# A change to a kernel

A Trainium2 kernel in Tile for eight cores. Each change is traced through the code before it is run; then its result is given, and at the end why.

## The inputs

The reference program's inputs, by name, type and shape, before any split over the cores:

~~~text
x: bfloat16 [2708, 128]
adj: bfloat16 [2708, 2708]
L0_gnn_W: bfloat16 [128, 128]
L0_gnn_b: bfloat16 [128]
L1_gnn_Wq: bfloat16 [1024, 128]
L1_gnn_Wk: bfloat16 [1024, 128]
L1_gnn_Wv: bfloat16 [1024, 128]
L1_gnn_Wo: bfloat16 [128, 1024]
L2_gnn_W_n: bfloat16 [128, 128]
L2_gnn_b_n: bfloat16 [128]
L2_gnn_W_c: bfloat16 [128, 128]
L2_gnn_b_c: bfloat16 [128]
L2_gnn_gamma: bfloat16 [128]
L2_gnn_beta: bfloat16 [128]
L3_gnn_weight: bfloat16 [128, 128]
L3_gnn_bias: bfloat16 [128]
L3_gnn_w1: bfloat16 [128, 256]
L3_gnn_b1: bfloat16 [128]
~~~

## The kernel

This version passes the check below. Parts that the changes do not touch are left out, as marked.

~~~python
import numpy as np
import concourse.bass as bass
import concourse.tile as tile
from concourse import mybir
BF = mybir.dt.bfloat16
F32 = mybir.dt.float32
AF = mybir.ActivationFunctionType
OP = mybir.AluOpType
AX = mybir.AxisListType
PSUM = bass.MemoryType.PSUM
# ... lines 11 to 22 stand in the diff
    return 677 * (k // 2) + 339 * (k % 2) + 113 * t
def cw(k, t):
    return 112 if (k % 2 == 1 and t == 2) else 113
def input_shard_spec():
    return {}
def kernel(tc, ins, outs):
    nc = tc.nc
    out = outs[0]
    x, adj = ins["x"], ins["adj"]
    ident_d = nc.inline_tensor(np.eye(128, dtype=np.float32), name="ident_c")
    mt = np.zeros((8, 128, 4), np.float32)
    for c in range(8):
        mt[c, :, 0] = c % 2
        mt[c, :, 1] = 1 - c % 2
        mt[c, :, 2] = 1.0
        if c % 2:
# ... lines 39 to 46 stand in the diff
    why = "the core index is below 8"
    own = nc.s_assert_within((pid >> 1) * 677 + half * 339, 0, 2370, skip_runtime_bounds_check_because=why)
    shr = nc.s_assert_within((pid >> 1) * 677 + 338, 0, 2369, skip_runtime_bounds_check_because=why)
    def load_own(eng, tl, src):
        eng.dma_start(out=tl[:, 0:2, :], in_=src[bass.ds(own, 226), :].rearrange("(t p) d -> p t d", p=113))
        eng.dma_start(out=tl[0:112, 2, :], in_=src[bass.ds(own + 226, 112), :])
        eng.dma_start(out=tl[112:113, 2, :], in_=src[bass.ds(shr, 1), :])
    def layernorm(pool, src, P, T, outt, eps):
        st = pool.tile([P, T, 6], F32, name="ln_st")
        mv = pool.tile([P, T, 2], F32, name="ln_mv")
        rs = pool.tile([P, T], F32, name="ln_rs")
        for t in range(T):
            nc.vector.bn_stats(out=st[:, t, :], in_=src[:, t, :])
            nc.vector.bn_aggr(out=mv[:, t, :], in_=st[:, t, :])
        nc.scalar.activation(out=rs[:], in_=mv[:, :, 1], func=AF.Ln, bias=eps[:P])
        nc.scalar.activation(out=rs[:], in_=rs[:], func=AF.Exp, scale=-0.5)
        for t in range(T):
            nc.vector.tensor_scalar(out=outt[:, t, :], in0=src[:, t, :], scalar1=mv[:, t, 0:1],
                                    scalar2=rs[:, t:t + 1], op0=OP.subtract, op1=OP.mult)
    with tc.tile_pool(name="glob", bufs=1) as G:
        identf = G.tile([128, 128], F32, name="identf")
        ident = G.tile([128, 128], BF, name="ident")
        mk = G.tile([128, 4], F32, name="mk")
        eps = G.tile([128, 1], F32, name="eps")
        x1 = G.tile([113, 3, 128], F32, name="x1")
        nc.sync.dma_start(out=identf[:], in_=ident_d[:])
        nc.sync.dma_start(out=mk[:], in_=mask_d[bass.ds(pid, 1), :, :].rearrange("a p c -> p (a c)"))
# ... lines 74 to 80 stand in the diff
                    tc.tile_pool(name="sap2", bufs=1, space=PSUM) as PA:
                xa = S.tile([128, NT, 128], BF, name="xa")
                nc.vector.memset(xa[:, 21, :], 0.0)
                nc.sync.dma_start(out=xa[:, 0:21, :], in_=x[0:2688, :].rearrange("(t p) d -> p t d", p=128))
                nc.sync.dma_start(out=xa[0:20, 21, :], in_=x[2688:2708, :])
                xo = S.tile([113, 3, 128], BF, name="xo")
                load_own(nc.sync, xo, x)
                W0 = S.tile([128, 128], BF, name="W0")
                nc.sync.dma_start(out=W0[:], in_=ins["L0_gnn_W"][:, :])
                b0 = S.tile([1, 128], BF, name="b0")
                nc.sync.dma_start(out=b0[:], in_=ins["L0_gnn_b"][None, :])
                one1 = S.tile([1, 128], BF, name="one1")
                nc.vector.memset(one1[:], 1.0)
# ... lines 94 to 101 stand in the diff
                        nc.sync.dma_start(out=at[0:113, :], in_=adj[bass.ds(own + 113 * t, 113), :])
                    else:
# ... lines 104 to 110 stand in the diff
                            nc.tensor.transpose(ps[:mw, m - a, :113], at[0:113, m * 128:m * 128 + mw], ident[0:113, 0:113])
                        nc.vector.tensor_copy(out=adjTo[:mw, a:b, t * 113:(t + 1) * 113], in_=ps[:mw, 0:b - a, :113])
                for i in range(NT):
                    nw = tw(i)
# ... lines 115 to 126 stand in the diff
                h0T = S.tile([128, NT, 128], BF, name="h0T")
                for a in range(0, NT, 8):
                    b = min(a + 8, NT)
                    ps = PT.tile([128, 8, 128], BF, name="tp", tag="tp")
                    for m in range(a, b):
                        nc.tensor.transpose(ps[:, m - a, :], h0[:, m, :], ident[:])
                    nc.vector.tensor_scalar(out=h0T[:, a:b, :], in0=ps[:, 0:b - a, :], scalar1=0.0, scalar2=None, op0=OP.max)
                dis = S.tile([128, NT], F32, name="dis")
# ... lines 135 to 154 left out
                for t in range(3):
                    ps = PA.tile([113, 128], F32, name="l0", tag="l0")
                    for m in range(NT):
                        mw = tw(m)
                        nc.tensor.matmul(ps[:], lhsT=adjTo[:mw, m, t * 113:(t + 1) * 113], rhs=fcs[:mw, m, :],
                                         start=m == 0, stop=m == NT - 1)
                    nc.vector.scalar_tensor_tensor(out=x1[:, t, :], in0=ps[:], scalar=diso[:, t:t + 1], in1=xo[:, t, :],
                                                   op0=OP.mult, op1=OP.add)
                h1 = S.tile([113, 3, 128], BF, name="h1")
                layernorm(S, x1, 113, 3, h1, eps)
                ps = PT.tile([128, 8, 128], BF, name="tp", tag="tp")
                for t in range(3):
                    nc.tensor.transpose(ps[:, t, 0:113], h1[:, t, :], ident[0:113, 0:113])
# ... lines 168 to 176 stand in the diff
                    nc.vector.tensor_scalar(out=hA[:], in0=h1T[:], scalar1=mk[:, 1:2], scalar2=None, op0=OP.mult)
                    nc.vector.scalar_tensor_tensor(out=hA[:, 1:339], in0=h1T[:, 0:338], scalar=mk[:, 0:1], in1=hA[:, 1:339],
                                                   op0=OP.mult, op1=OP.add)
                    nc.vector.scalar_tensor_tensor(out=hA[:, 0:1], in0=h1T[:, 338:339], scalar=mk[:, 0:1], in1=hA[:, 0:1],
                                                   op0=OP.mult, op1=OP.add)
# ... lines 182 to 184 left out
                    def load_w(nm):
# ... lines 186 to 193 left out
                    wv = S.tile([128, 1024], BF, name="wv", tag="wv")
                    nc.vector.tensor_copy(out=wv[:].rearrange("p (b c) -> p b c", b=8), in_=ps[:])
                    vn = S.tile([113, 3, 1024], BF, name="vn")
                    for t in range(3):
                        for s in range(2):
                            ps = PQ.tile([128, 512], F32, name="qp", tag="qp")
                            nc.tensor.matmul(ps[:113, :], lhsT=hX[s][:, t * 113:(t + 1) * 113], rhs=wv[:, s * 512:(s + 1) * 512],
                                             start=True, stop=True)
# ... lines 202 to 216 stand in the diff
                            ps = PQ.tile([128, 512], F32, name="qp", tag="qp")
                            for c in range(c0, c0 + n):
                                for g in range(4):
                                    nc.tensor.matmul(ps[32 * g:32 * g + 32, (c - c0) * WIN:(c - c0 + 1) * WIN],
                                                     lhsT=wp[:, c, :], rhs=hX[c // 64][:, RG[g]:RG[g] + WIN],
                                                     start=True, stop=True)
                            src = ps[:, 0:n * WIN].rearrange("p (c r) -> p c r", r=WIN)
                            if i % 2:
# ... lines 225 to 230 stand in the diff
                    for b in range(16):
                        ps = PQ.tile([128, 8, 128], BF, name="tq", tag="tq")
                        for c in range(8):
                            cc = b * 8 + c
                            nc.tensor.transpose(ps[0:8, c, :], wo[:, cc * 8:cc * 8 + 8], ident[:])
                        wob = S.tile([8, 8, 128], BF, name="wob", tag="wv")
                        nc.vector.tensor_copy(out=wob[:], in_=ps[0:8, :, :])
                        nc.sync.dma_start(out=wod[:, b * 8:(b + 1) * 8, :], in_=wob[:])
                with tc.tile_pool(name="pe", bufs=4) as EP, tc.tile_pool(name="po", bufs=2) as OPL, \
                        tc.tile_pool(name="ps", bufs=2, space=PSUM) as PS, tc.tile_pool(name="pacc", bufs=1, space=PSUM) as PC:
                    accs = []
                    for i in range(2):
                        a_ = PC.tile([128, 339], F32, name=f"acc{i}")
# ... lines 244 to 279 stand in the diff
                for t in range(3):
                    w = cw(k, t)
# ... lines 282 to 289 stand in the diff
                wt = S.tile([128, cols // 128, 128], BF, name="wt_" + nm)
                for b in range(cols // 128):
                    ps = pool.tile([128, 128], BF, name="tw", tag="tw")
                    nc.tensor.transpose(ps[:], w[:, b * 128:(b + 1) * 128], ident[:])
                    nc.vector.tensor_copy(out=wt[:, b, :], in_=ps[:])
                return wt
            def load_col(nm):
                v = S.tile([128, 1], BF, name="v_" + nm)
                nc.sync.dma_start(out=v[:], in_=ins[nm][:].unsqueeze(1))
                vf = S.tile([128, 1], F32, name="f_" + nm)
                nc.vector.tensor_copy(out=vf[:], in_=v[:])
                return vf
            mine = S.tile([128, 384], BF, name="mine")
            nc.gpsimd.memset(mine[:], 0.0)
            xm = S.tile([113, 3, 128], F32, name="xm")
            nc.vector.tensor_copy(out=xm[:, 0:2, :], in_=x1[:, 0:2, :])
            nc.vector.tensor_scalar(out=xm[:, 2, :], in0=x1[:, 2, :], scalar1=mk[0:113, 2:3], scalar2=None, op0=OP.mult)
            with tc.tile_pool(name="op", bufs=1) as OS, tc.tile_pool(name="opp", bufs=1, space=PSUM) as PO:
                OT = OS.tile([128, WIN * 128], BF, name="OT")
                WT = OS.tile([128, 128, 128], BF, name="WT")
                nc.vector.memset(OT[:], 0.0)
# ... lines 311 to 317 stand in the diff
                nc.vector.memset(yA[:], 0.0)
                nc.vector.memset(yB[:], 0.0)
                for s, yy in ((0, yA), (1, yB)):
                    pg = [PO.tile([128, WIN], F32, name=f"pg{g}", tag=f"pg{g}") for g in range(4)]
                    for c in range(64):
# ... lines 323 to 328 left out
                nc.vector.scalar_tensor_tensor(out=yT[:], in0=yA[:, 0:339], scalar=mk[:, 1:2], in1=yB[:, 0:339], op0=OP.mult, op1=OP.add)
                nc.vector.scalar_tensor_tensor(out=yT[:, 0:338], in0=yA[:, 1:339], scalar=mk[:, 0:1], in1=yT[:, 0:338], op0=OP.mult, op1=OP.add)
                nc.vector.scalar_tensor_tensor(out=yT[:, 338:339], in0=yA[:, 0:1], scalar=mk[:, 0:1], in1=yT[:, 338:339], op0=OP.mult, op1=OP.add)
                for t in range(3):
                    ps = PO.tile([113, 128], F32, name="yt", tag="yt")
                    nc.tensor.transpose(ps[:], yT[:, t * 113:(t + 1) * 113], identf[:])
                    nc.vector.tensor_tensor(out=mine[0:113, t * 128:(t + 1) * 128], in0=ps[:], in1=xm[:, t, :], op=OP.add)
            def allgather(dst, src):
                with tc.collective(replica_groups=GROUPS, shared_outs=[dst[:]], sems=1) as cc:
                    (recv,) = cc.sems
                    cc.remote_dma_broadcast_einops(dst[:], src[:], remote_sem=recv, repeat="R p f -> S p R f")
                    cc.wait_inc(recv, 16, acquire=[dst[:]])
            zall = S.tile([128, 8, 384], BF, name="zall")
            allgather(zall, mine)
            zp = zall[:].rearrange("p (u s) f -> p u s f", s=2)
            nc.vector.scalar_tensor_tensor(out=zp[96:113, :, 0, 256:384], in0=zp[96:113, :, 1, 256:384], scalar=mk[96:113, 3:4],
                                           in1=zp[96:113, :, 0, 256:384], op0=OP.mult, op1=OP.add)
            zt = zall[0:113].rearrange("p k (t f) -> p (k t) f", t=3)
            h2 = S.tile([113, 24, 128], BF, name="h2")
            gT = S.tile([128, 339], BF, name="gT")
            gall = S.tile([128, 8, 339], BF, name="gall")
# ... lines 350 to 363 stand in the diff
                agg = L.tile([113, 3, 128], BF, name="agg")
                aggT = L.tile([128, 339], BF, name="aggT")
                WnT = load_t("L2_gnn_W_n", 128, PT)
                WcT = load_t("L2_gnn_W_c", 128, PT)
                for t in range(3):
                    ps = PT.tile([113, 128], F32, name="ag", tag="mm")
                    for kt in range(24):
                        w = cw(kt // 3, kt % 3)
                        nc.tensor.matmul(ps[:], lhsT=adjc[0:w, kt, t * 113:(t + 1) * 113], rhs=h2[0:w, kt, :],
                                         start=kt == 0, stop=kt == 23)
                    nc.vector.tensor_scalar(out=agg[:, t, :], in0=ps[:], scalar1=ideg[:, t:t + 1], scalar2=None, op0=OP.mult)
                    pt = PT.tile([128, 128], BF, name="tw", tag="tw")
                    nc.tensor.transpose(pt[:, 0:113], agg[:, t, :], ident[0:113, 0:113])
                    nc.vector.tensor_copy(out=aggT[:, t * 113:(t + 1) * 113], in_=pt[:, 0:113])
                ps = PT.tile([128, 512], F32, name="mm", tag="mm")
# ... lines 379 to 381 left out
                for kt in range(24):
                    w, c0 = cw(kt // 3, kt % 3), cs(kt // 3, kt % 3)
                    pt = PT.tile([128, 2, 128], BF, name="t2", tag="t2")
# ... lines 385 to 394 left out
                for k in range(8):
                    w, c0 = 339 - k % 2, cs(k, 0)
                    ps = PT.tile([128, 512], F32, name="mm", tag="mm")
                    nc.tensor.matmul(ps[:, 0:w], lhsT=WcT[:, 0, :], rhs=h2T[:, c0:c0 + w], start=True, stop=True)
                    nc.vector.scalar_tensor_tensor(out=hp[:, c0:c0 + w], in0=ps[:, 0:w], scalar=bsum[:], in1=gall[:, k, 0:w],
                                                   op0=OP.add, op1=OP.add)
                    nc.vector.bn_stats(out=st[:, k, :], in_=hp[:, c0:c0 + w])
                nc.vector.bn_aggr(out=mv[:], in_=st[:])
                rs = L.tile([128, 1], F32, name="rs")
                sh = L.tile([128, 1], F32, name="sh")
                nc.scalar.activation(out=rs[:], in_=mv[:, 1:2], func=AF.Ln, bias=eps[:])
                nc.scalar.activation(out=rs[:], in_=rs[:], func=AF.Exp, scale=-0.5)
                nc.vector.tensor_tensor(out=rs[:], in0=rs[:], in1=gam[:], op=OP.mult)
                nc.vector.tensor_tensor(out=sh[:], in0=mv[:, 0:1], in1=rs[:], op=OP.mult)
# ... lines 409 to 442 stand in the diff
            nc.sync.dma_start(out=b3[:], in_=ins["L3_gnn_bias"][None, :])
            one3 = S.tile([1, 128], BF, name="one3")
# ... lines 445 to 491 stand in the diff
                    nc.sync.dma_start(out=out[r0:r0 + 339, :].rearrange("(t p) d -> p t d", p=113), in_=res[:, 3 * k:3 * k + 3, :])
                else:
                    nc.sync.dma_start(out=out[r0:r0 + 226, :].rearrange("(t p) d -> p t d", p=113), in_=res[:, 3 * k:3 * k + 2, :])
                    nc.sync.dma_start(out=out[r0 + 226:r0 + 338, :], in_=res[0:112, 3 * k + 2, :])
~~~

## The check

Each version is built for the chip and then run in the instruction-level simulator with its race detector on. The run must end, and the outputs must be finite and agree with the reference within bounds. A version can fail by a data race, a semaphore race, a deadlock, NaN or inf, wrong values, a read of memory that it has not written, or a refusal by the build. The simulator fills memory that was never written with NaN and refuses most reads of bytes that still belong to an earlier tile. Tile gives a tile its slot at its first write; tiles of one tag take their slots in the order in which the code first writes them, while other ready work may be reordered; a deadlock over slots is found when the kernel is built.

## Change 1, to the kernel above

~~~diff
--- before.py
+++ after.py
@@ -11,12 +11,30 @@
 N, D = 2708, 128
 NT = 22
 NH = 16
-HALF = 1354
+CH = 452
+HALF = 3 * CH
+N0 = [0, N - HALF]
 RG = [0, 84, 169, 253]
 WIN = 86
 GROUPS = [list(range(8))]
-QW = [339, 339, 338, 338]
-QO = [0, 339, 678, 1016]
+TAIL0 = N - 32
+GRP = [7] * 16 + [8] * 2
+KT = []
+for _q, _n in enumerate(GRP):
+    KT += [(_q, _h) for _h in range(1 if _n == 7 else 2)]
+NK = len(KT)
+def subset_tables():
+    m = np.zeros((128, NK, 128), np.float32)
+    mc = np.zeros((128, NK, 128), np.float32)
+    wn = np.zeros((128, NK), np.float32)
+    f0 = np.concatenate([[0], np.cumsum(GRP)])
+    for kt, (q, h) in enumerate(KT):
+        for r in range(128):
+            bits = [(r >> b) & 1 for b in range(7)] + ([h] if GRP[q] == 8 else [])
+            for b, v in enumerate(bits):
+                (m if v else mc)[f0[q] + b, kt, r] = 1.0
+            wn[r, kt] = GRP[q] - sum(bits)
+    return m, mc, wn
 def tw(i):
     return 128 if i < 21 else 20
 def cs(k, t):
@@ -39,8 +57,18 @@
             mt[c, 112, 2] = 0.0
         mt[c, 112, 3] = 1.0
     mask_d = nc.inline_tensor(mt, name="mask_c")
+    m_, mc_, wn_ = subset_tables()
+    bft = mybir.dt.np(BF)
+    subs_d = nc.inline_tensor(m_.reshape(128, NK * 128).astype(bft), name="subs_c")
+    subc_d = nc.inline_tensor(mc_.reshape(128, NK * 128).astype(bft), name="subc_c")
+    wn_d = nc.inline_tensor(wn_, name="wn_c")
+    tl = np.zeros((128, 16), np.float32)
+    tl[np.arange(128) % 32 >= 12, 8:] = 1.0
+    tail_d = nc.inline_tensor(tl, name="tail_c")
     vd = nc.dram_tensor("vd", [339 * 1024], BF)
-    od = nc.dram_tensor("od", [4, 8, WIN * 128], BF)
+    qd = nc.dram_tensor("qd", [8, NH * N], BF)
+    kd = nc.dram_tensor("kd", [8, NH * N], BF)
+    od = nc.dram_tensor("od", [8, NH * N], BF)
     wod = nc.dram_tensor("wod", [8, 128, 128], BF)
     pid = nc.sync.partition_id()
     half = pid & 1
@@ -74,7 +102,7 @@
         nc.vector.memset(eps[:], 1e-5)
         nc.vector.tensor_copy(out=ident[:], in_=identf[:])
         with tc.tile_pool(name="attn", bufs=1) as A:
-            expA = A.tile([128, NT, N], BF, name="expA")
+            expA = A.tile([128, 22, N], BF, name="expA")
             h1T = A.tile([128, 339], BF, name="h1T")
             with tc.tile_pool(name="sa", bufs=1) as S, tc.tile_pool(name="sab", bufs=3) as SB, \
                     tc.tile_pool(name="sap", bufs=2, space=PSUM) as PT, \
@@ -94,8 +122,8 @@
                 dall = S.tile([128, NT], F32, name="dall")
                 down = S.tile([113, 3], F32, name="down")
                 nc.vector.memset(dall[:], 1.0)
-                adjTo = S.tile([128, NT, 339], BF, name="adjTo")
-                CH = [(0, 8), (8, 16), (16, 21), (21, 22)]
+                adjTo = G.tile([128, NT, 339], BF, name="adjTo")
+                TCH = [(0, 8), (8, 16), (16, 21), (21, 22)]
                 for t in range(3):
                     at = SB.tile([128, N], BF, name="at", tag="at")
                     if t < 2:
@@ -104,7 +132,7 @@
                         nc.sync.dma_start(out=at[0:112, :], in_=adj[bass.ds(own + 226, 112), :])
                         nc.sync.dma_start(out=at[112:113, :], in_=adj[bass.ds(shr, 1), :])
                     nc.vector.tensor_reduce(out=down[:, t:t + 1], in_=at[0:113, :], axis=AX.X, op=OP.add)
-                    for a, b in CH:
+                    for a, b in TCH:
                         ps = PT.tile([128, 8, 128], BF, name="tp", tag="tp")
                         mw = tw(a)
                         for m in range(a, b):
@@ -115,12 +143,15 @@
                     at = SB.tile([128, N], BF, name="at", tag="at")
                     nc.sync.dma_start(out=at[:nw, :], in_=adj[i * 128:i * 128 + nw, :])
                     nc.vector.tensor_reduce(out=dall[:nw, i:i + 1], in_=at[:nw, :], axis=AX.X, op=OP.add)
-                    for a, b in CH:
+                    for a, b in ((0, 8), (8, 16), (16, 22)):
                         ps = PT.tile([128, 8, 128], BF, name="tp", tag="tp")
-                        mw = tw(a)
                         for m in range(a, b):
-                            nc.tensor.transpose(ps[:mw, m - a, :nw], at[:nw, m * 128:m * 128 + mw], ident[:nw, :nw])
-                        nc.scalar.activation(out=expA[:mw, a:b, i * 128:i * 128 + nw], in_=ps[:mw, 0:b - a, :nw],
+                            if m < 21:
+                                nc.tensor.transpose(ps[:, m - a, :nw], at[:nw, m * 128:m * 128 + 128], ident[:nw, :nw])
+                            else:
+                                for c in range(4):
+                                    nc.tensor.transpose(ps[32 * c:32 * c + 32, m - a, :nw], at[:nw, TAIL0:N], ident[:nw, :nw])
+                        nc.scalar.activation(out=expA[:, a:b, i * 128:i * 128 + nw], in_=ps[:, 0:b - a, :nw],
                                              func=AF.Exp, scale=2.0)
                 h0 = S.tile([128, NT, 128], BF, name="h0")
                 layernorm(S, xa, 128, NT, h0, eps)
@@ -168,9 +199,10 @@
                 nc.vector.tensor_scalar(out=h1T[:].rearrange("p (t c) -> p t c", t=3), in0=ps[:, 0:3, 0:113],
                                         scalar1=0.0, scalar2=None, op0=OP.max)
             with tc.tile_pool(name="qkv", bufs=1) as Q:
-                qT = Q.tile([128, WIN * 128], BF, name="qT")
-                kT = Q.tile([128, WIN * 128], BF, name="kT")
-                va = Q.tile([128, NH, NT, 16], BF, name="va")
+                va = Q.tile([128, NH, 21, 16], BF, name="va")
+                vt = Q.tile([128, 4, 16], BF, name="vt")
+                kts = Q.tile([128, 4, 4, 32], BF, name="kts")
+                ks = [Q.tile([128, N], BF, name=f"ks{a}") for a in range(4)]
                 with tc.tile_pool(name="pq", bufs=1) as S, tc.tile_pool(name="pqp", bufs=2, space=PSUM) as PQ:
                     hA = S.tile([128, 339], BF, name="hA")
                     hB = S.tile([128, 339], BF, name="hB")
@@ -202,15 +234,23 @@
                             nc.scalar.copy(out=vn[:, t, s * 512:(s + 1) * 512], in_=ps[:113, :])
                     nc.sync.dma_start(out=vd[:].rearrange("(t p c) -> p t c", t=3, p=113), in_=vn[:])
                     nc.gpsimd.memset(va[:], 1.0)
+                    nc.gpsimd.memset(kts[:], 0.0)
+                    for a in range(4):
+                        nc.gpsimd.memset(ks[a][:], 0.0)
+                    tlf = S.tile([128, 16], F32, name="tlf")
+                    nc.sync.dma_start(out=tlf[:], in_=tail_d[:, :])
+                    nc.vector.tensor_copy(out=vt[:], in_=tlf[:].unsqueeze(1).to_broadcast([128, 4, 16]))
                     for hh in range(NH):
                         o = hh * N * 8
-                        nc.sync.dma_start(out=va[:, hh, 0:21, 0:8], in_=vd[o:o + 21504].rearrange("(m p h) -> p m h", p=128, h=8))
-                        nc.sync.dma_start(out=va[0:20, hh, 21, 0:8], in_=vd[o + 21504:o + 21664].rearrange("(p h) -> p h", h=8))
-                    for nm, dst in (("L1_gnn_Wq", qT), ("L1_gnn_Wk", kT)):
+                        nc.sync.dma_start(out=va[:, hh, :, 0:8], in_=vd[o:o + 21504].rearrange("(m p h) -> p m h", p=128, h=8))
+                        p0 = 32 * (hh % 4) + 12
+                        nc.sync.dma_start(out=vt[p0:p0 + 20, hh // 4, 0:8], in_=vd[o + 21504:o + 21664].rearrange("(p h) -> p h", h=8))
+                    for nm, dd in (("L1_gnn_Wq", qd), ("L1_gnn_Wk", kd)):
                         ps = load_w(nm)
                         wp = S.tile([128, 128, 32], BF, name="wp", tag="wp")
                         nc.gpsimd.memset(wp[:], 0.0)
                         nc.vector.tensor_copy(out=wp[:, :, 0:8], in_=ps[:].rearrange("p b (c h) -> p (b c) h", h=8))
+                        dst = S.tile([128, WIN * 128], BF, name="qk", tag="qk")
                         dv = dst[:].rearrange("p (r c) -> p c r", c=128)
                         for i, c0 in enumerate(range(0, 128, 5)):
                             n = min(5, 128 - c0)
@@ -225,6 +265,14 @@
                                 nc.scalar.copy(out=dv[:, c0:c0 + n, :], in_=src)
                             else:
                                 nc.vector.tensor_copy(out=dv[:, c0:c0 + n, :], in_=src)
+                        for g in range(4):
+                            lo = 4 * g * N - RG[g] * 128
+                            nc.sync.dma_start(out=dd[:, 4 * g * N:4 * (g + 1) * N], in_=dst[32 * g:32 * g + 8, lo:lo + 4 * N])
+                    for b in range(4):
+                        for a in range(4):
+                            for c in range(3):
+                                o = (4 * b + a) * N
+                                nc.sync.dma_start(out=kts[32 * c + 8 * a:32 * c + 8 * a + 8, b, a, :], in_=kd[:, o + TAIL0:o + N])
                     wo = S.tile([128, 1024], BF, name="wo", tag="wld")
                     nc.sync.dma_start(out=wo[:, 0:512], in_=ins["L1_gnn_Wo"][:, bass.ds(half * 512, 512)])
                     nc.sync.dma_start(out=wo[:, 512:1024], in_=ins["L1_gnn_Wo"][:, bass.ds(512 - half * 512, 512)])
@@ -244,36 +292,58 @@
                         nc.vector.memset(a_[:], 1.0)
                         accs.append(a_)
                     it = 0
-                    for j4 in range(4):
-                        for g in range(4):
-                            hh = 4 * g + j4
-                            lt = hh * N - RG[g] * 128
-                            p0 = 32 * g
+                    for b in range(4):
+                        qs = OPL.tile([128, N], BF, name="qs", tag="qs")
+                        for c in range(3):
+                            nc.sync.dma_start(out=qs[32 * c:32 * c + 32, :],
+                                              in_=qd[:, 4 * b * N:4 * (b + 1) * N].rearrange("h (a n) -> a h n", a=4))
+                        pts = []
+                        for a in range(4):
+                            o = (4 * b + a) * N
+                            for c in range(3):
+                                nc.sync.dma_start(out=ks[a][32 * c + 8 * a:32 * c + 8 * a + 8, :], in_=kd[:, o:o + N])
+                            if a == 0:
+                                for hf in range(2):
+                                    ps = PS.tile([128, 3, 512], F32, name="sc", tag="sc")
+                                    for c in range(3):
+                                        for a2 in range(4):
+                                            n0 = N0[hf] + c * CH
+                                            nc.tensor.matmul(ps[32 * a2:32 * a2 + 32, c, 0:CH], lhsT=kts[32 * c:32 * c + 32, b, a2, :],
+                                                             rhs=qs[32 * c:32 * c + 32, n0:n0 + CH], start=True, stop=True)
+                                    pt = OPL.tile([128, HALF], BF, name="pt", tag=f"pt{hf}")
+                                    nc.scalar.activation(out=pt[:].rearrange("p (c n) -> p c n", c=3), in_=ps[:, :, 0:CH],
+                                                         func=AF.Exp, scale=128 ** -0.5)
+                                    nc.vector.tensor_tensor(out=pt[:], in0=pt[:], in1=expA[:, 21, N0[hf]:N0[hf] + HALF], op=OP.mult)
+                                    pts.append(pt)
+                            hh = 4 * b + a
                             for hf in range(2):
-                                n0 = lt + hf * HALF
                                 acc = accs[it % 2]
                                 it += 1
-                                for m in range(NT):
-                                    mw = tw(m)
-                                    ps = PS.tile([128, 1536], F32, name="sc", tag="sc")
-                                    for c0 in (0, 512, 1024):
-                                        c1 = min(c0 + 512, HALF)
-                                        nc.tensor.matmul(ps[:mw, c0:c1], lhsT=kT[p0:p0 + 32, lt + m * 128:lt + m * 128 + mw],
-                                                         rhs=qT[p0:p0 + 32, n0 + c0:n0 + c1], start=True, stop=True)
+                                for m in range(21):
+                                    ps = PS.tile([128, 3, 512], F32, name="sc", tag="sc")
+                                    for c in range(3):
+                                        n0 = N0[hf] + c * CH
+                                        nc.tensor.matmul(ps[:, c, 0:CH], lhsT=ks[a][32 * c:32 * c + 32, m * 128:m * 128 + 128],
+                                                         rhs=qs[32 * c:32 * c + 32, n0:n0 + CH], start=True, stop=True)
                                     e = EP.tile([128, HALF], BF, name="e", tag="e")
-                                    nc.scalar.activation(out=e[:mw, :], in_=ps[:mw, 0:HALF], func=AF.Exp, scale=128 ** -0.5)
-                                    nc.vector.tensor_tensor(out=e[:mw, :], in0=e[:mw, :], in1=expA[:mw, m, hf * HALF:(hf + 1) * HALF],
-                                                            op=OP.mult)
+                                    nc.scalar.activation(out=e[:].rearrange("p (c n) -> p c n", c=3), in_=ps[:, :, 0:CH],
+                                                         func=AF.Exp, scale=128 ** -0.5)
+                                    nc.vector.tensor_tensor(out=e[:], in0=e[:], in1=expA[:, m, N0[hf]:N0[hf] + HALF], op=OP.mult)
                                     for j in range(4):
-                                        nc.tensor.matmul(acc[32 * j:32 * j + 16, 0:QW[j]], lhsT=va[:mw, hh, m, :],
-                                                         rhs=e[:mw, QO[j]:QO[j] + QW[j]], start=m == 0, stop=m == NT - 1)
+                                        nc.tensor.matmul(acc[32 * j:32 * j + 16, :], lhsT=va[:, hh, m, :],
+                                                         rhs=e[:, 339 * j:339 * j + 339], start=m == 0, stop=False)
+                                for j in range(4):
+                                    nc.tensor.matmul(acc[32 * j:32 * j + 16, :], lhsT=vt[32 * a:32 * a + 32, b, :],
+                                                     rhs=pts[hf][32 * a:32 * a + 32, 339 * j:339 * j + 339], start=False, stop=True)
                                 rec = OPL.tile([128, 339], F32, name="rec", tag="rec")
                                 nc.vector.reciprocal(out=rec[:], in_=acc[:])
                                 nc.vector.stream_shuffle(out=rec[:], in_=rec[:], mask=[8] * 32)
                                 on = OPL.tile([128, 339], BF, name="on", tag="on")
                                 nc.vector.tensor_tensor(out=on[:], in0=acc[:], in1=rec[:], op=OP.mult)
                                 for j in range(4):
-                                    nc.sync.dma_start(out=od[g, :, n0 + QO[j]:n0 + QO[j] + QW[j]], in_=on[32 * j:32 * j + 8, 0:QW[j]])
+                                    sk = 4 if (hf == 1 and j == 0) else 0
+                                    o = hh * N + N0[hf] + 339 * j + sk
+                                    nc.sync.dma_start(out=od[:, o:o + 339 - sk], in_=on[32 * j:32 * j + 8, sk:339])
         with tc.tile_pool(name="post", bufs=1) as S:
             adjc = S.tile([113, 24, 339], BF, name="adjc")
             for k in range(8):
@@ -282,8 +352,6 @@
                     r0 = cs(k, t)
                     nc.sync.dma_start(out=adjc[0:w, 3 * k + t, 0:338], in_=adj[r0:r0 + w, bass.ds(own, 338)])
                     nc.sync.dma_start(out=adjc[0:w, 3 * k + t, 338:339], in_=adj[r0:r0 + w, bass.ds(shr, 1)])
-            adjo = S.tile([113, 3, N], BF, name="adjo")
-            load_own(nc.sync, adjo, adj)
             def load_t(nm, cols, pool, eng=nc.scalar):
                 w = S.tile([128, cols], BF, name="w_" + nm)
                 nc.sync.dma_start(out=w[:], in_=ins[nm][:, :])
@@ -311,7 +379,7 @@
                 for g in range(4):
                     lo = 4 * g * N - RG[g] * 128
                     nc.sync.dma_start(out=WT[32 * g:32 * g + 8, :, :], in_=wod[:, :, :])
-                    nc.sync.dma_start(out=OT[32 * g:32 * g + 8, lo:lo + 4 * N], in_=od[g, :, lo:lo + 4 * N])
+                    nc.sync.dma_start(out=OT[32 * g:32 * g + 8, lo:lo + 4 * N], in_=od[:, 4 * g * N:4 * (g + 1) * N])
                 ov = OT[:].rearrange("p (r c) -> p r c", c=128)
                 yA = OS.tile([128, 340], F32, name="yA")
                 yB = OS.tile([128, 340], F32, name="yB")
@@ -350,14 +418,18 @@
             h2T = S.tile([128, N], BF, name="h2T")
             x2T = S.tile([128, N], BF, name="x2T")
             hp = S.tile([128, N], F32, name="hp")
-            x3 = S.tile([113, 24, 128], F32, name="x3")
-            h3 = S.tile([113, 24, 128], BF, name="h3")
-            h3T = S.tile([128, N], BF, name="h3T")
-            aT = S.tile([128, N], F32, name="aT")
-            bT = S.tile([128, N], F32, name="bT")
-            bown = S.tile([128, 339], F32, name="bown")
-            bd = nc.dram_tensor("bd", [128, N], F32)
-            nc.vector.memset(x3[:], 0.0)
+            x3s = S.tile([113, 24, 128], F32, name="x3s")
+            h3 = S.tile([128, NT, 128], BF, name="h3")
+            h3T = S.tile([128, NT * 128], BF, name="h3T")
+            h3o = S.tile([128, 339], BF, name="h3o")
+            h3d = nc.dram_tensor("h3d", [128, N], BF)
+            V = S.tile([128, NK, N], BF, name="V")
+            U = S.tile([128, NK, 339], BF, name="U")
+            Un = S.tile([128, NK, 339], BF, name="Un")
+            ub = S.tile([128, NK], F32, name="ub")
+            wn = S.tile([128, NK], F32, name="wn")
+            nc.sync.dma_start(out=wn[:], in_=wn_d[:, :])
+            nc.vector.memset(x3s[:], 0.0)
             with tc.tile_pool(name="l2", bufs=1) as L, tc.tile_pool(name="l2p", bufs=2, space=PSUM) as PT:
                 layernorm(L, zt, 113, 24, h2, eps)
                 nc.vector.tensor_scalar(out=h2[:], in0=h2[:], scalar1=0.0, scalar2=None, op0=OP.max)
@@ -409,34 +481,66 @@
                 nc.vector.tensor_tensor(out=sh[:], in0=bet[:], in1=sh[:], op=OP.subtract)
                 nc.scalar.activation(out=hp[:], in_=hp[:], func=AF.Relu, scale=rs[:], bias=sh[:])
                 nc.vector.tensor_tensor(out=hp[:], in0=hp[:], in1=x2T[:], op=OP.add)
+                x3 = L.tile([128, NT, 128], F32, name="x3")
+                nc.vector.memset(x3[:, 21, :], 0.0)
+                for a in range(0, NT, 4):
+                    b = min(a + 4, NT)
+                    ps = PT.tile([128, 4, 128], F32, name="t3", tag="mm")
+                    for m in range(a, b):
+                        w = tw(m)
+                        nc.tensor.transpose(ps[0:w, m - a, :], hp[:, m * 128:m * 128 + w], identf[:])
+                    e_ = min(b, 21)
+                    nc.vector.tensor_copy(out=x3[:, a:e_, :], in_=ps[:, 0:e_ - a, :])
+                    if b == NT:
+                        nc.vector.tensor_copy(out=x3[0:20, 21, :], in_=ps[0:20, 21 - a, :])
+                layernorm(L, x3, 128, NT, h3, eps)
+                nc.vector.tensor_scalar(out=h3[:], in0=h3[:], scalar1=0.0, scalar2=None, op0=OP.max)
+                for a in range(0, NT, 8):
+                    b = min(a + 8, NT)
+                    pt = PT.tile([128, 8, 128], BF, name="t2", tag="t2")
+                    for m in range(a, b):
+                        nc.tensor.transpose(pt[:, m - a, :], h3[:, m, :], ident[:])
+                    nc.vector.tensor_copy(out=h3T[:, a * 128:b * 128].rearrange("p (m c) -> p m c", c=128), in_=pt[:, 0:b - a, :])
+                nc.sync.dma_start(out=h3d[:, :], in_=h3T[:, 0:N])
+                nc.sync.dma_start(out=h3o[:, 0:338], in_=h3d[:, bass.ds(own, 338)])
+                nc.sync.dma_start(out=h3o[:, 338:339], in_=h3d[:, bass.ds(shr, 1)])
                 for kt in range(24):
                     w, c0 = cw(kt // 3, kt % 3), cs(kt // 3, kt % 3)
                     pt = PT.tile([128, 128], F32, name="t3", tag="mm")
                     nc.tensor.transpose(pt[0:w, :], hp[:, c0:c0 + w], identf[:])
-                    nc.vector.tensor_copy(out=x3[0:w, kt, :], in_=pt[0:w, :])
-                layernorm(L, x3, 113, 24, h3, eps)
-                nc.vector.tensor_scalar(out=h3[:], in0=h3[:], scalar1=0.0, scalar2=None, op0=OP.max)
-                for kt in range(24):
-                    w, c0 = cw(kt // 3, kt % 3), cs(kt // 3, kt % 3)
-                    pt = PT.tile([128, 2, 128], BF, name="t2", tag="t2")
-                    nc.tensor.transpose(pt[:, 0, 0:w], h3[0:w, kt, :], ident[0:w, 0:w])
-                    nc.vector.tensor_copy(out=h3T[:, c0:c0 + w], in_=pt[:, 0, 0:w])
-                w1T = load_t("L3_gnn_w1", 256, PT)
-                b1 = load_col("L3_gnn_b1")
-                for c0 in range(0, N, 512):
-                    c1 = min(N, c0 + 512)
+                    nc.vector.tensor_copy(out=x3s[0:w, kt, :], in_=pt[0:w, :])
+                w1 = L.tile([128, 256], BF, name="w1")
+                nc.sync.dma_start(out=w1[:], in_=ins["L3_gnn_w1"][:, :])
+                b1 = L.tile([128, 1], BF, name="b1")
+                nc.sync.dma_start(out=b1[:], in_=ins["L3_gnn_b1"][:].unsqueeze(1))
+                sub = [L.tile([128, NK * 128], BF, name=f"sub{i}") for i in range(2)]
+                nc.sync.dma_start(out=sub[0][:], in_=subs_d[:, :])
+                nc.sync.dma_start(out=sub[1][:], in_=subc_d[:, :])
+                mw_ = [S.tile([128, NK * 128], BF, name=f"mw{i}") for i in range(2)]
+                for i in range(2):
+                    for c0 in range(0, NK * 128, 512):
+                        ps = PT.tile([128, 512], F32, name="mm", tag="mm")
+                        nc.tensor.matmul(ps[:], lhsT=w1[:, i * 128:(i + 1) * 128], rhs=sub[i][:, c0:c0 + 512], start=True, stop=True)
+                        nc.vector.tensor_copy(out=mw_[i][:, c0:c0 + 512], in_=ps[:])
+                ps = PT.tile([128, 512], F32, name="mm", tag="mm")
+                for kt in range(NK):
+                    nc.tensor.matmul(ps[:, kt:kt + 1], lhsT=sub[1][:, kt * 128:(kt + 1) * 128], rhs=b1[:], start=True, stop=True)
+                nc.vector.tensor_copy(out=ub[:], in_=ps[:, 0:NK])
+                for kt in range(NK):
                     ps = PT.tile([128, 512], F32, name="mm", tag="mm")
-                    nc.tensor.matmul(ps[:, 0:c1 - c0], lhsT=w1T[:, 0, :], rhs=h3T[:, c0:c1], start=True, stop=True)
-                    nc.scalar.copy(out=aT[:, c0:c1], in_=ps[:, 0:c1 - c0])
-                    ps = PT.tile([128, 512], F32, name="mm", tag="mm")
-                    nc.tensor.matmul(ps[:, 0:c1 - c0], lhsT=w1T[:, 1, :], rhs=h3T[:, c0:c1], start=True, stop=True)
-                    nc.vector.tensor_scalar(out=bT[:, c0:c1], in0=ps[:, 0:c1 - c0], scalar1=b1[:], scalar2=None, op0=OP.add)
-                nc.sync.dma_start(out=bd[:, :], in_=bT[:])
-                nc.sync.dma_start(out=bown[:, 0:338], in_=bd[:, bass.ds(own, 338)])
-                nc.sync.dma_start(out=bown[:, 338:339], in_=bd[:, bass.ds(shr, 1)])
-            sel = S.tile([128, 225], BF, name="sel")
-            nc.vector.memset(sel[:], 0.0)
-            nc.vector.memset(sel[:, 112:113], 1.0)
+                    nc.tensor.matmul(ps[:, 0:339], lhsT=mw_[1][:, kt * 128:(kt + 1) * 128], rhs=h3o[:], start=True, stop=True)
+                    nc.scalar.activation(out=U[:, kt, :], in_=ps[:, 0:339], func=AF.Exp, bias=ub[:, kt:kt + 1])
+                    nc.vector.tensor_scalar(out=Un[:, kt, :], in0=U[:, kt, :], scalar1=wn[:, kt:kt + 1], scalar2=None, op0=OP.mult)
+            with tc.tile_pool(name="vp", bufs=2, space=PSUM) as PV:
+                for kt in range(NK):
+                    for hf in range(2):
+                        ps = PV.tile([128, 3, 512], F32, name="vps", tag="vps")
+                        for c in range(3):
+                            c0 = N0[hf] + c * CH
+                            nc.tensor.matmul(ps[:, c, 0:CH], lhsT=mw_[0][:, kt * 128:(kt + 1) * 128], rhs=h3T[:, c0:c0 + CH],
+                                             start=True, stop=True)
+                        nc.scalar.activation(out=V[:, kt, N0[hf]:N0[hf] + HALF].rearrange("p (c n) -> p c n", c=3), in_=ps[:, :, 0:CH],
+                                             func=AF.Exp, scale=-1.0)
             w3 = S.tile([128, 128], BF, name="w3")
             nc.sync.dma_start(out=w3[:], in_=ins["L3_gnn_weight"][:, :])
             b3 = S.tile([1, 128], BF, name="b3")
@@ -445,47 +549,52 @@
             nc.vector.memset(one3[:], 1.0)
             inc = S.tile([128, 384], F32, name="inc")
             nc.gpsimd.memset(inc[:], 0.0)
-            with tc.tile_pool(name="l3", bufs=2) as L, tc.tile_pool(name="postb", bufs=3) as SB, tc.tile_pool(name="l3s", bufs=1, space=PSUM) as PS, \
-                    tc.tile_pool(name="l3p", bufs=1, space=PSUM) as PT:
+            kof = []
+            for q in range(18):
+                kof.append([k for k in range(NK) if KT[k][0] == q])
+            with tc.tile_pool(name="l3", bufs=3) as L, tc.tile_pool(name="l3d", bufs=2, space=PSUM) as PD, \
+                    tc.tile_pool(name="l3n", bufs=2, space=PSUM) as PN, tc.tile_pool(name="l3s", bufs=1, space=PSUM) as PS:
+                sup = PS.tile([128, 339], F32, name="sup")
+                for jt in range(NT):
+                    jw = tw(jt)
+                    j0 = jt * 128
+                    S_ = PS.tile([128, 339], F32, name="S_", tag="S_")
+                    for qp in range(9):
+                        dps = PD.tile([128, 2, 512], F32, name="dps", tag="dps")
+                        nps = []
+                        for s_ in range(2):
+                            ks_ = kof[2 * qp + s_]
+                            n_ = PN.tile([128, 339], F32, name="nps", tag="nps")
+                            nps.append(n_)
+                            for i, kt in enumerate(ks_):
+                                nc.tensor.matmul(dps[:jw, s_, 0:339], lhsT=V[:, kt, j0:j0 + jw], rhs=U[:, kt, :],
+                                                 start=i == 0, stop=i == len(ks_) - 1)
+                            for i, kt in enumerate(ks_):
+                                nc.tensor.matmul(n_[:jw, :], lhsT=V[:, kt, j0:j0 + jw], rhs=Un[:, kt, :],
+                                                 start=i == 0, stop=i == len(ks_) - 1)
+                        ln = L.tile([128, 2, 339], F32, name="ln", tag="ln")
+                        nc.scalar.activation(out=ln[:jw], in_=dps[:jw, :, 0:339], func=AF.Ln)
+                        r_ = L.tile([128, 2, 339], BF, name="r_", tag="r_")
+                        nc.scalar.activation(out=r_[:jw], in_=ln[:jw], func=AF.Exp, scale=-1.0)
+                        for s_ in range(2):
+                            R = L.tile([128, 339], BF, name="R", tag="R")
+                            nc.vector.tensor_tensor(out=R[:jw], in0=nps[s_][:jw, :], in1=r_[:jw, s_, :], op=OP.mult)
+                            nc.tensor.matmul(S_[:jw, :], lhsT=ident[:jw, :jw], rhs=R[:jw, :], start=qp == 0 and s_ == 0,
+                                             stop=qp == 8 and s_ == 1)
+                    wt = L.tile([128, 339], BF, name="wt", tag="wt")
+                    nc.vector.tensor_tensor(out=wt[:jw], in0=S_[:jw, :], in1=adjTo[:jw, jt, :], op=OP.mult)
+                    nc.tensor.matmul(sup[:], lhsT=h3[:jw, jt, :], rhs=wt[:jw, :], start=jt == 0, stop=jt == NT - 1)
+                sT = L.tile([128, 339], BF, name="sT")
+                nc.vector.tensor_copy(out=sT[:], in_=sup[:])
                 for t in range(3):
-                    sp = PS.tile([113, 3072], F32, name="sp", tag="sp")
-                    for i in range(113):
-                        sg = SB.tile([128, N], BF, name="sg", tag="sg")
-                        nc.scalar.activation(out=sg[:], in_=aT[:], func=AF.Sigmoid, bias=bown[:, t * 113 + i:t * 113 + i + 1])
-                        for c0 in range(0, N, 512):
-                            c1 = min(N, c0 + 512)
-                            nc.tensor.matmul(sp[:, c0:c1], lhsT=sel[:, 112 - i:225 - i], rhs=sg[:, c0:c1],
-                                             start=i == 0, stop=i == 112)
-                    wv = L.tile([113, N], BF, name="wv", tag="wv")
-                    nc.vector.tensor_tensor(out=wv[:], in0=sp[:, 0:N], in1=adjo[:, t, :], op=OP.mult)
-                    wT = L.tile([113, 24, 113], BF, name="wT", tag="wT")
-                    su = PT.tile([113, 512], F32, name="su", tag="su")
-                    for k in range(8):
-                        pt = PT.tile([113, 3, 128], BF, name="t4", tag="t4")
-                        for q in range(3):
-                            w, c0 = cw(k, q), cs(k, q)
-                            nc.tensor.transpose(pt[0:w, q, 0:113], wv[:, c0:c0 + w], ident[0:113, 0:113])
-                        nq = 3 if k % 2 == 0 else 2
-                        nc.vector.tensor_copy(out=wT[:, 3 * k:3 * k + nq, :], in_=pt[:, 0:nq, 0:113])
-                        if nq == 2:
-                            nc.vector.tensor_copy(out=wT[0:112, 3 * k + 2, :], in_=pt[0:112, 2, 0:113])
-                    for kt in range(24):
-                        w = cw(kt // 3, kt % 3)
-                        nc.tensor.matmul(su[:, 0:128], lhsT=wT[0:w, kt, :], rhs=h3[0:w, kt, :], start=kt == 0, stop=kt == 23)
-                    sb = L.tile([113, 128], BF, name="sb", tag="sb")
-                    nc.vector.tensor_copy(out=sb[:], in_=su[:, 0:128])
-                    pt = PT.tile([128, 3, 128], BF, name="t5", tag="t4")
-                    nc.tensor.transpose(pt[:, 0, 0:113], sb[:], ident[0:113, 0:113])
-                    sT = L.tile([128, 113], BF, name="sT", tag="sT")
-                    nc.vector.tensor_copy(out=sT[:], in_=pt[:, 0, 0:113])
-                    su2 = PT.tile([113, 512], F32, name="su2", tag="su")
-                    nc.tensor.matmul(su2[:, 0:128], lhsT=sT[:], rhs=w3[:], start=True, stop=False)
-                    nc.tensor.matmul(su2[:, 0:128], lhsT=one3[:, 0:113], rhs=b3[:], start=False, stop=True)
-                    nc.vector.tensor_copy(out=inc[0:113, t * 128:(t + 1) * 128], in_=su2[:, 0:128])
+                    su = PS.tile([113, 128], F32, name="su", tag="S_")
+                    nc.tensor.matmul(su[:], lhsT=sT[:, t * 113:(t + 1) * 113], rhs=w3[:], start=True, stop=False)
+                    nc.tensor.matmul(su[:], lhsT=one3[:, 0:113], rhs=b3[:], start=False, stop=True)
+                    nc.vector.tensor_copy(out=inc[0:113, t * 128:(t + 1) * 128], in_=su[:])
             iall = S.tile([128, 8, 384], F32, name="iall")
             allgather(iall, inc)
             res = S.tile([113, 24, 128], BF, name="res")
-            nc.vector.tensor_tensor(out=res[:], in0=x3[:], in1=iall[0:113].rearrange("p k (t f) -> p (k t) f", t=3), op=OP.add)
+            nc.vector.tensor_tensor(out=res[:], in0=x3s[:], in1=iall[0:113].rearrange("p k (t f) -> p (k t) f", t=3), op=OP.add)
             for k in range(8):
                 r0 = cs(k, 0)
                 if k % 2 == 0:
~~~

### Trace

1. Hunks in diff order.
- Constants: `CH = 452`, `HALF = 1356`, `N0 = [0, 1352]`, `GRP` (18 groups), `KT`, `NK`, `subset_tables`.
- Inline tables subs, subc, wn and tail; DRAM `qd`, `kd` and a reshaped `od`.
- `adjTo` moves from pool `S` to `G`; `CH` there becomes `TCH`; block 21 of `expA` becomes four 32-row copies of the last 32 nodes.
- `qT`/`kT` go; `vt`, `kts` and four `ks` come; `qk` staging goes to DRAM.
- The attention loop is rewritten with `qs`, `pt0`/`pt1` and scores `[128, 3, 512]`.
- `adjo` is removed.
- Pool `post`: `x3s`, `h3`, `h3T`, `h3o`, `V`, `U`, `Un`, `ub`, `wn`, `mw_` replace `x3`, `aT`, `bT`, `bown`, `sel`.
- The L3 loop is rewritten over `NK` subsets, with pools `vp`, `l3`, `l3d`, `l3n`, `l3s`.

2. Constants. Sixteen groups of 7 give 112 features and two of 8 give 16, so 128 in all. `NK` = 16·1 + 2·2 = 20. Halves cover 0..1355 and 1352..2707, which overlap by 4 columns. 4·339 = 1356 matches the `acc` slices. The overlap is not stored twice: `sk = 4 if (hf == 1 and j == 0)`.

3. Is the tail right? `TAIL0` is 2676, so rows 12..31 of each 32-row copy are nodes 2688..2707. `tl[np.arange(128) % 32 >= 12, 8:] = 1.0` leaves rows 0..11 zero in `vt`, and the values land at `p0 = 32 * (hh % 4) + 12`, 20 rows. Duplicates therefore add zero to both numerator and denominator. The tail matmul reads `vt[32 * a:32 * a + 32, b, :]`, where `hh // 4` = b and `hh % 4` = a. These agree.

4. Are any key bytes unwritten? `nc.gpsimd.memset(ks[a][:], 0.0)` precedes the DMAs; head a fills rows 32c+8a..+8 and the other rows stay zero. `qs` is written on rows 0..95, and the matmuls read c = 0..2 only, which is rows 0..95. `kts` has its own memset. That closes unwritten reads here.

5. The `qs` load has `out=qs[32 * c:32 * c + 32, :]`, of shape (32, 2708), and a source rearranged to (4, 8, 2708). Element counts agree at 86656, and the order a, h matches rows 8a+h of `ks`. Whether the builder accepts differing dimension counts is not settled by printed lines, so no finding rests on it.

6. PSUM in attention: `sc` is 3 banks by 2 bufs = 6, and two accs make 8. Each matmul writes `ps[:, c, 0:CH]`, 452 fp32 in one bank. L3: `dps` 2·2 = 4, `nps` 2, `sup` 1, `S_` 1, total 8. `vp` takes 6. The limit of 8 banks of 2 KiB, as the Trainium skill gives on its PSUM page, is met.

7. SBUF in the projection phase, per partition and rounded to 32 bytes.
- G: 512 + 256 + 32 + 32 + 1536 + 14944 = 17312 on the printed tiles.
- A: 119168 + 704 = 119872.
- Q: `va` 10752, `vt` 128, `kts` 1024, `ks` 4·5440 = 21760, total 33664.
- `pq`: hA and hB 1408, `wv` 2048, `vn` 6144, `tlf` 64, `wp` 8192, `qk` 22016, `wld` 2048, total 41920.

The sum is 212768. The Trainium skill's SBUF page gives about 208 KiB usable, 212992 bytes. It fits by 224 bytes on the printed tiles; lines 182 to 193 are left out, so this place remains tight but is not a finding.

8. SBUF in attention: 17312 + 119872 + 33664 = 170848. `e` adds 4·2720 = 10880, `qs` 10880, `pt0`/`pt1` 10880, `rec` 2752 and `on` 1408. The result is 207648, inside the limit.

9. SBUF in `post`. Pool A is closed, but G stays (`adjTo` included). `S` is one pool with `bufs=1`, and each name is its own tag with its own slot. Printed tiles:
- `adjc` 24·339·2 = 16272, rounded to 16288
- `mine` 768, `xm` 1536, `zall` 6144, `h2` 6144, `gT` 704, `gall` 5440
- `h2T` 5440, `x2T` 5440, `hp` 10848, `x3s` 12288
- `h3` 5632, `h3T` 5632, `h3o` 704
- `V = S.tile([128, NK, N], BF, name="V")`: 20·2708·2 = 108320
- `U` and `Un`: 20·339·2 = 13560 each, 27136 rounded
- `ub` and `wn` 192

Running sum: `adjc` through `gall` 37024; through `x3s` 71040; through `h3o` 83008; with `V` 191328; with `U` and `Un` 218464; with `ub` and `wn` 218656.

10. That alone passes 212992. Still to add in the same pool: `mw_` 2·5120 = 10240, `inc` 1536, `iall` 8·384·4 = 12288, `res` 6144, and the small weights. `S` comes to about 248900, and G adds 17312, for about 266000 bytes. Even the 224 KiB of physical SRAM, 229376 bytes, is exceeded.

11. Could something shrink it? The removed tiles `adjo` (16256), `aT` and `bT` (10848 each) and `bown` are already left out of the sum. `x3`, `sub` and `w1` sit in nested pool `l2` and only add. The early tiles `adjc`, `zall`, `gall` and `hp` are dead by the L3 loop, but they have tags different from `V` in the same open pool, and without `offset=` slots are shared only within a tag. Nor does a late first write help: `V` gets a slot of its own 108320 bytes beside them. Nested `op`, with `OT` 22016 and `WT` 32768, would lie above `S` as well.

12. Remaining places, briefly. `h3d` is written by DMA, then read into `h3o`; Tile orders that dependence. `x3[:, 21, :]` is zeroed before rows 0..19 are filled, so `h3` is finite. In L3, `lhsT=V[:, kt, j0:j0 + jw]` with jt = 21 reads 2688..2707, which is written by half 1. `adjTo[:mw, 21]` with mw = 20 matches jw = 20. The sigmoid sum as numerator over product uses wn = number of zero bits and is consistent: each zero bit contributes the factor from b. No value fault is seen.

13. Weighing: the attention rewrite holds up, with its tightest place at 224 bytes to spare. Pool `post` needs some 266000 bytes with G against about 212992, on every schedule and before any run. Only reuse of dead tiles across tags could save it, and nothing in the tag rule gives that. The forecast is a refusal by the build for lack of SBUF space.

Verdict before the run: the build refuses it (chance of passing: 14 in 100).

### Result

The version was refused by the build.

~~~text
ValueError: Not enough space for pool "post" with 245.03125 kb per partition, max_allocated=0 in MemoryType.SB. There was 190.90625 kb per partition left
Pool allocated at kernel.py:390
~~~

## Trying a fix

Steps 9 to 11 found this: `post` asks for 245.03125 KiB where `G` leaves 190.90625, 54.125 too much. The nested `op` must fit as well, so `V` is built per `jt` block in `l3`, and `U` takes the slot of the dead `adjc`.

~~~diff
--- before.py
+++ after.py
@@ -346,5 +346,5 @@
                                     nc.sync.dma_start(out=od[:, o:o + 339 - sk], in_=on[32 * j:32 * j + 8, sk:339])
         with tc.tile_pool(name="post", bufs=1) as S:
-            adjc = S.tile([113, 24, 339], BF, name="adjc")
+            adjc = S.tile([113, 24, 339], BF, name="adjc", tag="adjc")
             for k in range(8):
                 for t in range(3):
@@ -424,6 +424,5 @@
             h3o = S.tile([128, 339], BF, name="h3o")
             h3d = nc.dram_tensor("h3d", [128, N], BF)
-            V = S.tile([128, NK, N], BF, name="V")
-            U = S.tile([128, NK, 339], BF, name="U")
+            U = S.tile([128, NK, 339], BF, name="U", tag="adjc")
             Un = S.tile([128, NK, 339], BF, name="Un")
             ub = S.tile([128, NK], F32, name="ub")
@@ -532,14 +531,4 @@
                     nc.scalar.activation(out=U[:, kt, :], in_=ps[:, 0:339], func=AF.Exp, bias=ub[:, kt:kt + 1])
                     nc.vector.tensor_scalar(out=Un[:, kt, :], in0=U[:, kt, :], scalar1=wn[:, kt:kt + 1], scalar2=None, op0=OP.mult)
-            with tc.tile_pool(name="vp", bufs=2, space=PSUM) as PV:
-                for kt in range(NK):
-                    for hf in range(2):
-                        ps = PV.tile([128, 3, 512], F32, name="vps", tag="vps")
-                        for c in range(3):
-                            c0 = N0[hf] + c * CH
-                            nc.tensor.matmul(ps[:, c, 0:CH], lhsT=mw_[0][:, kt * 128:(kt + 1) * 128], rhs=h3T[:, c0:c0 + CH],
-                                             start=True, stop=True)
-                        nc.scalar.activation(out=V[:, kt, N0[hf]:N0[hf] + HALF].rearrange("p (c n) -> p c n", c=3), in_=ps[:, :, 0:CH],
-                                             func=AF.Exp, scale=-1.0)
             w3 = S.tile([128, 128], BF, name="w3")
             nc.sync.dma_start(out=w3[:], in_=ins["L3_gnn_weight"][:, :])
@@ -559,4 +548,12 @@
                     jw = tw(jt)
                     j0 = jt * 128
+                    Vj = L.tile([128, NK, 128], BF, name="Vj", tag="Vj")
+                    for k0 in range(0, NK, 8):
+                        k1 = min(k0 + 8, NK)
+                        vps = PD.tile([128, 8, 128], F32, name="vps", tag="dps")
+                        for kt in range(k0, k1):
+                            nc.tensor.matmul(vps[:, kt - k0, 0:jw], lhsT=mw_[0][:, kt * 128:(kt + 1) * 128],
+                                             rhs=h3T[:, j0:j0 + jw], start=True, stop=True)
+                        nc.scalar.activation(out=Vj[:, k0:k1, 0:jw], in_=vps[:, 0:k1 - k0, 0:jw], func=AF.Exp, scale=-1.0)
                     S_ = PS.tile([128, 339], F32, name="S_", tag="S_")
                     for qp in range(9):
@@ -568,8 +565,8 @@
                             nps.append(n_)
                             for i, kt in enumerate(ks_):
-                                nc.tensor.matmul(dps[:jw, s_, 0:339], lhsT=V[:, kt, j0:j0 + jw], rhs=U[:, kt, :],
+                                nc.tensor.matmul(dps[:jw, s_, 0:339], lhsT=Vj[:, kt, 0:jw], rhs=U[:, kt, :],
                                                  start=i == 0, stop=i == len(ks_) - 1)
                             for i, kt in enumerate(ks_):
-                                nc.tensor.matmul(n_[:jw, :], lhsT=V[:, kt, j0:j0 + jw], rhs=Un[:, kt, :],
+                                nc.tensor.matmul(n_[:jw, :], lhsT=Vj[:, kt, 0:jw], rhs=Un[:, kt, :],
                                                  start=i == 0, stop=i == len(ks_) - 1)
                         ln = L.tile([128, 2, 339], F32, name="ln", tag="ln")
~~~

Dropping `V` saves 108320 bytes and the shared slot 13568, so `post` needs 126 KiB and leaves about 64.9 for nested pools. `op` takes about 57.5 on printed and likely tiles; `l3` with three `Vj` takes 33.2. `vps` reuses the two-bank `dps` slots, so PSUM stays at 8 banks. `U` waits for the aggregation reads of `adjc`, without a cycle. The main risk is a fault in attention or in values that the refusal hid. Chance of passing: 70 in 100.

The patched version passed the check.

The run confirms the smaller pools fit and the outputs hold in the check; the patched version was not run on a chip. The patch cures the fault. It gives up computing `V` whole before the L3 loop: `vps` takes turns with `dps`, and `U` waits for the last read of `adjc`. The two savings were not tested apart. The size of `op` rested partly on left-out lines. `res` could likewise share the slot of `h2`.

## Why change 1 failed

A pool must fit whole: with `bufs=1` and without `offset=` it holds the sum of its tags, dead tiles included, beside the pools still open around it. The rule comes from the message and the per-tag slots. Before the change the largest tiles of `post` were `adjc` and `adjo`, about 16 kB each, and `adjTo` lay in a pool that closed before `post` opened, so `post` fitted. The change adds `V`, whose 108320 bytes are more than the 55424 by which the message finds `post` too large.

On a chip. The build refuses this version, so no program exists and nothing reaches a chip.

The trace in hindsight. Steps 9 to 11 decided it. Recounted, 218656 and 248864 hold; the message's total of 250912 bytes adds 2048 for small weights that step 10 left unsummed, some of them in left-out lines.

Steps 5 and 7 left the `qs` load and the tight projection sum open. The patched version leaves both as they were and passed, so both hold for the build. The message puts the free total at 212800 bytes if G is 17312, so the margin that steps 7 and 13 give as 224 bytes would be 32 on the printed tiles.

Step 13 names reuse across tags as the only saving. The patched version uses it for `U`, but gets most of its room by no longer holding `V` whole. No second fault showed.

To carry over. When a change adds a large tile to a pool, add up in bytes the largest tile of every tag times its buffers, for that pool and for the pools open at the same time, around it or nested in it, counting tiles that are already dead.
